# A change to a kernel

A Trainium2 kernel in Tile for eight cores. Each change is traced through the code before it is run; then its result is given, and at the end why.

## The reference

~~~python
import numpy as np
import jax
import jax.numpy as jnp
def _softmax(x, axis=-1):
    return jax.nn.softmax(x, axis=axis)
def _gelu(x):
    return jax.nn.gelu(x, approximate=True)
def _silu(x):
    return jax.nn.silu(x)
def _sigmoid(x):
    return jax.nn.sigmoid(x)
def _layernorm(x, axis=-1, eps=1e-05):
    m = jnp.mean(x, axis=axis, keepdims=True)
    v = jnp.var(x, axis=axis, keepdims=True)
    return (x - m) / jnp.sqrt(v + eps)
def _scatter_add(tgt, idx, src, axis=0):
    return tgt.at[idx].add(src)
def _segment_sum(src, seg, n):
    return jax.ops.segment_sum(src, seg, n)
kernel_name = 'mk_rec_standalone_d1_rec_r8_7edb0b'
def setup_float32(seed: int=0):
    np.random.seed(seed)
    _w = jnp.asarray
    def _rec_inputs():
        import jax
        import jax.numpy as jnp
        _rk = jax.random.key(0)
        r_x = -0.000520686 + 1.00062 * jax.random.normal(jax.random.fold_in(_rk, 1), (512, 2, 1024), jnp.float32)
        return r_x
    r_x = _rec_inputs()
    def _L0_rec_setup():
        import jax, jax.numpy as jnp
        import numpy as np
        B, L, D, F = (1024, 2, 1024, 4096)
        key = jax.random.key(0)
        k1, k2, k3 = jax.random.split(key, 3)
        scale = 1.0 / np.sqrt(D)
        x = jax.random.normal(k1, (B, L, D), dtype=jnp.float32)
        W_enc = jax.random.normal(k2, (L, D, F), dtype=jnp.float32) * scale
        b_enc = jnp.zeros((F,), dtype=jnp.float32)
        W_dec = jax.random.normal(k3, (L, F, D), dtype=jnp.float32) * scale
        b_dec = jnp.zeros((L, D), dtype=jnp.float32)
        return {'x': x, 'W_enc': W_enc, 'b_enc': b_enc, 'W_dec': W_dec, 'b_dec': b_dec}
    _L0_rec_all = _L0_rec_setup()
    _L0_rec_in = {k: v for k, v in _L0_rec_all.items() if k in ('W_enc', 'b_enc', 'W_dec', 'b_dec')}
    del _L0_rec_all
    return {'r_x': r_x, 'L0_rec_W_enc': _L0_rec_in['W_enc'], 'L0_rec_b_enc': _L0_rec_in['b_enc'], 'L0_rec_W_dec': _L0_rec_in['W_dec'], 'L0_rec_b_dec': _L0_rec_in['b_dec']}
def reference_float32(r_x, L0_rec_W_enc, L0_rec_b_enc, L0_rec_W_dec, L0_rec_b_dec):
    import jax
    import jax.numpy as jnp
    def _L0_rec_ref(x, W_enc, b_enc, W_dec, b_dec):
        import jax, jax.numpy as jnp
        import numpy as np
        B, L, D, F = (1024, 2, 1024, 4096)
        f = jax.nn.relu(jnp.einsum('bld,ldf->bf', x, W_enc) + b_enc)
        x_hat = jnp.einsum('bf,lfd->bld', f, W_dec) + b_dec
        return x_hat
    y = _L0_rec_ref(r_x, L0_rec_W_enc, L0_rec_b_enc, L0_rec_W_dec, L0_rec_b_dec)
    return y
_drawn_inputs = setup_float32
def setup_float32(seed=0):
    import zlib
    import numpy as np
    out = dict(_drawn_inputs(seed))
    spreads = {'L0_rec_b_enc': (0.0, 0.1), 'L0_rec_b_dec': (0.0, 0.1)}
    factors = {}
    for name, (base, spread) in spreads.items():
        noise = np.random.default_rng([zlib.crc32(name.encode()), seed]).standard_normal(out[name].shape)
        drawn = base * np.exp(spread * noise) if base else spread * noise
        out[name] = jnp.asarray(drawn.astype(out[name].dtype))
    for name, factor in factors.items():
        out[name] = (out[name] * factor).astype(out[name].dtype)
    return out
def setup_inputs():
    return {k: jnp.asarray(v).astype(jnp.bfloat16) for k, v in setup_float32(0).items()}
def reference(**inputs):
    out = reference_float32(**{k: v.astype(jnp.float32) for k, v in inputs.items()})
    return jax.tree.map(lambda v: v.astype(jnp.bfloat16), out)
~~~

## The kernel

This version passes the check below.

~~~python
from concourse import mybir
from concourse.libnrt import PhysicalAddress, logical_to_physical_core_id, get_dma_mask_from_physical
BF = mybir.dt.bfloat16
F32 = mybir.dt.float32
RELU = mybir.ActivationFunctionType.Relu
def input_shard_spec():
    c8 = ("core_a", "core_b", "hbm")
    return {
        "L0_rec_W_enc": (None, None, c8),
        "L0_rec_b_enc": (c8,),
        "L0_rec_W_dec": (None, None, c8),
        "L0_rec_b_dec": (None, c8),
    }
def first8(mask):
    bits = [i for i in range(16) if mask >> i & 1]
    assert len(bits) >= 8
    return sum(1 << i for i in bits[:8])
def kernel(tc, ins, outs):
    nc = tc.nc
    x = ins["r_x"].rearrange("b l d -> b (l d)")
    we = ins["L0_rec_W_enc"].rearrange("l d f -> (l d) f")
    be = ins["L0_rec_b_enc"]
    wd = ins["L0_rec_W_dec"].rearrange("l (r p c j) d -> c p (l r) (j d)", r=8, p=128, j=2)
    bd = ins["L0_rec_b_dec"]
    out = outs[0].rearrange("(t p) l d -> p t l d", p=128)
    with tc.sbuf_pool(name="sb", bufs=1) as sb, tc.psum_pool(name="ps", bufs=1) as ps:
        dummy = sb.tile([128, 512], BF, name="dummy")
        bes = sb.tile([128, 4], BF, name="bes")
        bef = sb.tile([128, 4], F32, name="bef")
        bds = sb.tile([128, 2, 128], BF, name="bds")
        fT = [[sb.tile([128, 256], BF, name=f"fT{h}_{j}") for j in range(4)] for h in range(2)]
        fA = [[sb.tile([128, 8, 256], BF, name=f"fA{h}_{j}") for j in range(4)] for h in range(2)]
        ORDER = [(0, 0), (1, 0), (0, 1), (1, 1), (2, 0), (3, 0), (2, 1), (3, 1)]
        o01 = sb.tile([128, 2, 8, 128], BF, name="o01")
        oA = [[o01[:, t] if t < 2 and l == 0 else sb.tile([128, 4 if t >= 2 and (t, l) != (3, 0) else 8, 128], BF, name=f"oA{t}_{l}")[:]
               for l in range(2)] for t in range(4)]
        part = [sb.tile([128, 2, 128], F32, name=f"part{t}") for t in range(4)]
        oL = {i: sb.tile([128, 4, 128], BF, name=f"oL{i}") for i in (4, 6, 7)}
        wds = [sb.tile([128, 2, 8, 2, 128], BF, name=f"wds{c}") for c in range(2)]
        pe = [[ps.tile([128, 256], F32, name=f"pe{h}_{j}") for j in range(4)] for h in range(2)]
        xT, W = {}, {}
        with tc.manual_schedule():
            nc.vector.memset(dummy[:], 0.0)
            def load_x(k0, nk, h0, nh):
                t = sb.tile([128, nk, 256 * nh], BF, name=f"xT{k0}_{h0}")
                nc.sync.dma_start_transpose(out=t[:], in_=x[256 * h0:256 * (h0 + nh), 128 * k0:128 * (k0 + nk)])
                for i in range(nk):
                    for h in range(nh):
                        xT[k0 + i, h0 + h] = t[:, i, 256 * h:256 * h + 256]
            def load_w(eng, k0, nk):
                t = sb.tile([128, nk, 512], BF, name=f"W{k0}")
                eng.dma_start(out=t[:], in_=we[k0 * 128:(k0 + nk) * 128, :].rearrange("(i p) f -> p i f", i=nk))
                for i in range(nk):
                    W[k0 + i] = t[:, i, :]
            def load_wd(eng, c, l, r0=0, nr=8):
                eng.dma_start(out=wds[c][:, l, r0:r0 + nr].rearrange("p r j d -> p r (j d)"),
                              in_=wd[c, :, l * 8 + r0:l * 8 + r0 + nr, :])
            S, A = nc.sync, nc.scalar
            load_x(0, 1, 0, 2)
            load_w(A, 0, 1)
            load_w(A, 1, 2)
            load_w(A, 3, 2)
            load_x(1, 2, 0, 2)
            load_x(3, 2, 0, 2)
            for k0, nk in ((5, 2), (7, 1)):
                load_x(k0, nk, 0, 2)
                load_w(S, k0, nk)
            xd = [sb.tile([128, 8, 256], BF, name=f"xd{h}") for h in range(2)]
            def load_xd(h):
                for i in range(4):
                    c0 = 1024 + 256 * i
                    S.dma_start(out=xd[h][32 * i:32 * i + 32, :, :],
                                in_=x[256 * h:256 * h + 256, c0:c0 + 256].rearrange("(b c) k -> c b k", c=32))
            load_xd(0)
            for i in range(0, 8, 2):
                t = sb.tile([128, 2, 512], BF, name=f"W{8 + i}")
                S.dma_start(out=t[:], in_=we[1024:2048, :].rearrange("(p j) f -> p j f", j=8)[:, i:i + 2, :])
                W[8 + i], W[9 + i] = t[:, 0, :], t[:, 1, :]
            load_xd(1)
            A.dma_start(out=bes[:], in_=be.rearrange("(p j) -> p j", j=4))
            S.dma_start(out=bds[:], in_=bd[:, :].partition_broadcast(128))
            load_wd(S, 0, 0)
            load_wd(S, 0, 1, 0, 4)
            load_wd(S, 0, 1, 4, 4)
            nc.vector.tensor_copy(bef[:], bes[:])
            for h in range(2):
                for j in range(8):
                    if (h, j) == (1, 0):
                        for q in range(2):
                            t = sb.tile([128, 128], BF, name=f"xT8_1{q}")
                            nc.vector.transpose(t[:], xd[1][:, 4 * q:4 * q + 4, 0:256:8])
                            xT[8, 1, q] = t[:]
                        continue
                    t = sb.tile([128, 256], BF, name=f"xT{8 + j}_{h}")
                    nc.vector.transpose(t[:], xd[h][:, :, j:256:8])
                    xT[8 + j, h] = t[:]
            for i in range(10):
                nc.tensor.matmul(pe[1][3][:], dummy[:, 0:128], dummy[:, 0:256], start=True, stop=True)
            def enc(k, h, js=range(4)):
                for j in js:
                    nc.tensor.matmul(pe[h][j][:], W[k][:, j:512:4], xT[k, h], start=(k == 0), stop=(k == 15))
            for k in range(8):
                enc(k, 0)
                enc(k, 1)
            for k in range(8, 13):
                enc(k, 0)
            for j in range(4):
                for k in range(13, 16):
                    enc(k, 0, [j])
            for q in range(2):
                for j in range(4):
                    nc.tensor.matmul(pe[1][j][:, 128 * q:128 * q + 128], W[8][:, j:512:4], xT[8, 1, q], start=False, stop=False)
            for k in range(9, 13):
                enc(k, 1)
            for j in range(4):
                for k in range(13, 16):
                    enc(k, 1, [j])
            acc0 = [pe[0][t][:].rearrange("p (l d) -> p l d", l=2) for t in range(4)]
            acc1 = [pe[1][0], pe[1][1], pe[1][2], pe[1][3], pe[0][0], pe[0][1], pe[0][2], pe[0][3], pe[1][0]]
            with tc.collective(replica_groups=[list(range(8))],
                               shared_outs=[f[:] for fh in fA for f in fh] + [o01[:]] + [oA[t][l] for t, l in ORDER[2:]] + [o[:] for o in oL.values()],
                               sems=18) as cc:
                def relu(h, j):
                    nc.scalar.activation(fT[h][j][:], pe[h][j][:], RELU, bias=bef[:, j:j + 1])
                done = cc.sems[17]
                far = {4: cc.sems[14], 6: cc.sems[15], 7: cc.sems[16]}
                early = far[7]
                bsem = {(0, 0): 0, (0, 1): 1, (0, 2): 2, (0, 3): 2, (1, 0): 3, (1, 1): 4, (1, 2): 5, (1, 3): 6}
                def bcast(h, j):
                    sem = cc.sems[bsem[h, j]]
                    inc = cc.remote_dma_broadcast_einops(fA[h][j][:], fT[h][j][:], remote_sem=sem, local_sem=done,
                                                         repeat="R p f -> S p R f")
                    if (h, j) == (0, 3):
                        cc.wait_inc(sem, 2 * inc, acquire=[fA[0][2][:], fA[0][3][:]])
                    elif (h, j) != (0, 2):
                        cc.wait_inc(sem, inc, acquire=[fA[h][j][:]])
                    if (h, j) != (1, 3):
                        sent(h, j)
                def sent(h, j, **kw):
                    cc.wait_inc(done, nc.gpsimd.remote_dma_broadcast_local_sem_inc, acquire_for_writing=[fT[h][j][:]], **kw)
                for j in range(4):
                    relu(0, j)
                relu(1, 0)
                load_wd(A, 1, 0)
                relu(1, 1)
                load_wd(A, 1, 1, 0, 4)
                load_wd(A, 1, 1, 4, 4)
                relu(1, 2)
                relu(1, 3)
                for h, j in ((0, 0), (0, 1), (1, 0), (1, 1), (0, 2), (0, 3), (1, 2)):
                    bcast(h, j)
                def dec0(t, j):
                    for r in range(8):
                        c = (t % 2) * 128
                        nc.tensor.matmul(acc0[t], fA[t // 2][j][:, r, c:c + 128], wds[0][:, :, r, j, :],
                                         start=(j == 0 and r == 0), stop=(j == 1 and r == 7))
                def fin0(t):
                    nc.vector.tensor_tensor(part[t][:], acc0[t], bds[:], mybir.AluOpType.add)
                def dec1(b, t, j, l, d0=0, d1=128):
                    for r in range(8):
                        c = (t % 2) * 128
                        nc.tensor.matmul(acc1[b][:, 0:d1 - d0], fA[t // 2][j][:, r, c:c + 128], wds[1][:, l, r, j - 2, d0:d1],
                                         start=(j == 2 and r == 0), stop=(j == 3 and r == 7))
                def fin1(b, t, l, d0=0, d1=128):
                    nc.vector.tensor_tensor(oA[t][l][:, 0, d0:d1], acc1[b][:, 0:d1 - d0], part[t][:, l, d0:d1], mybir.AluOpType.add)
                P, SP, ACT = mybir.EngineType.Pool, mybir.EngineType.SP, mybir.EngineType.Activation
                def store(eng, t, l, o, c0):
                    w = 128 * o.shape[1]
                    eng.dma_start(out=out[:, t, l, c0:c0 + w], in_=o.rearrange("p r d -> p (r d)"))
                def gather(pieces):
                    for arm in tc.SwitchCoreId([P, SP, ACT]):
                        lg = arm.logical
                        me, base = lg % 8, lg - lg % 8
                        phys = [logical_to_physical_core_id(base + r, arm.node_id_4) for r in range(8)]
                        pa0 = PhysicalAddress.from_phys(phys[0])
                        masks = [first8(get_dma_mask_from_physical(phys[r], phys[0])) for r in range(8)]
                        if 7 in pieces:
                            sent(1, 3, block_collective=me == 0)
                        for i in pieces:
                            t, l = ORDER[i]
                            o, split, sem = oA[t][l], i in far, cc.sems[6 + max(i, 1)]
                            ls = early if i in (0, 1, 7) else done
                            if me:
                                if split and me >= 4:
                                    o, sem = oL[i][:], far[i]
                                for d0, d1 in ((0, 64), (64, 128)) if i == 7 else ((0, 128),):
                                    cc.remote_dma(o[:, me % (4 if split else 8), d0:d1], oA[t][l][:, 0, d0:d1], remote_sem=sem, local_sem=ls,
                                                  pid=pa0.pnc, routing_id=pa0.rid, dma_engine_mask=masks[me])
                                if i < 6:
                                    cc.wait_inc(ls, 8, acquire_for_writing=[oA[t][l]])
                                elif i == 7:
                                    cc.wait_inc(done, 8, acquire_for_writing=[oA[2][1]], block_collective=True)
                                    cc.wait_inc(early, 16, acquire_for_writing=[oA[3][1]], block_collective=True)
                                continue
                            if i == 0:
                                continue
                            if i == 1:
                                cc.wait_inc(sem, 112, acquire=[o01[:]])
                                nc.sync.dma_start(out=out[:, 0:2, 0, :], in_=o01[:].rearrange("p t r d -> p t (r d)"))
                                continue
                            cc.wait_inc(sem, 8 * (7 if not split else 6 if i == 7 else 3), acquire=[o])
                            store(nc.scalar if i in (2, 6) else nc.sync, t, l, o, 0)
                            if split:
                                cc.wait_inc(far[i], 64 if i == 7 else 32, acquire=[oL[i][:]])
                                store(nc.sync, t, l, oL[i][:], 512)
                for h in range(2):
                    for j in range(2):
                        for t in (2 * h, 2 * h + 1):
                            dec0(t, j)
                    fin0(2 * h)
                    fin0(2 * h + 1)
                for i, (t, l) in enumerate(ORDER):
                    if i == 7:
                        for b, d in ((7, 0), (8, 64)):
                            dec1(b, t, 2, l, d, d + 64)
                            dec1(b, t, 3, l, d, d + 64)
                            fin1(b, t, l, d, d + 64)
                        break
                    if i == 4:
                        dec1(4, 2, 2, 0)
                        dec1(5, 3, 2, 0)
                    elif i != 5:
                        dec1(i, t, 2, l)
                    dec1(i, t, 3, l)
                    fin1(i, t, l)
                    if i == 1:
                        gather((0, 1))
                        bcast(1, 3)
                gather(range(2, 8))
~~~

## The check

Each version is built for the chip and then run in the instruction-level simulator with its race detector on. The run must end, and the outputs must be finite and agree with the reference within bounds. A version can fail by a data race, a semaphore race, a deadlock, NaN or inf, wrong values, a read of memory that it has not written, or a refusal by the build. The simulator fills memory that was never written with NaN and refuses most reads of bytes that still belong to an earlier tile. Tile gives a tile its slot at its first write; tiles of one tag take their slots in the order in which the code first writes them, while other ready work may be reordered; a deadlock over slots is found when the kernel is built.

## Change 1, to the kernel above

~~~diff
--- before.py
+++ after.py
@@ -31,6 +31,7 @@
         fT = [[sb.tile([128, 256], BF, name=f"fT{h}_{j}") for j in range(4)] for h in range(2)]
         fA = [[sb.tile([128, 8, 256], BF, name=f"fA{h}_{j}") for j in range(4)] for h in range(2)]
         ORDER = [(0, 0), (1, 0), (0, 1), (1, 1), (2, 0), (3, 0), (2, 1), (3, 1)]
+        scr = sb.tile([1, 1], BF, name="scr")
         o01 = sb.tile([128, 2, 8, 128], BF, name="o01")
         oA = [[o01[:, t] if t < 2 and l == 0 else sb.tile([128, 4 if t >= 2 and (t, l) != (3, 0) else 8, 128], BF, name=f"oA{t}_{l}")[:]
                for l in range(2)] for t in range(4)]
@@ -119,11 +120,11 @@
             acc1 = [pe[1][0], pe[1][1], pe[1][2], pe[1][3], pe[0][0], pe[0][1], pe[0][2], pe[0][3], pe[1][0]]
             with tc.collective(replica_groups=[list(range(8))],
                                shared_outs=[f[:] for fh in fA for f in fh] + [o01[:]] + [oA[t][l] for t, l in ORDER[2:]] + [o[:] for o in oL.values()],
-                               sems=18) as cc:
+                               sems=13) as cc:
                 def relu(h, j):
                     nc.scalar.activation(fT[h][j][:], pe[h][j][:], RELU, bias=bef[:, j:j + 1])
-                done = cc.sems[17]
-                far = {4: cc.sems[14], 6: cc.sems[15], 7: cc.sems[16]}
+                done = cc.sems[12]
+                far = {4: cc.sems[4], 6: cc.sems[10], 7: cc.sems[11]}
                 early = far[7]
                 bsem = {(0, 0): 0, (0, 1): 1, (0, 2): 2, (0, 3): 2, (1, 0): 3, (1, 1): 4, (1, 2): 5, (1, 3): 6}
                 def bcast(h, j):
@@ -178,7 +179,7 @@
                             sent(1, 3, block_collective=me == 0)
                         for i in pieces:
                             t, l = ORDER[i]
-                            o, split, sem = oA[t][l], i in far, cc.sems[6 + max(i, 1)]
+                            o, split, sem = oA[t][l], i in far, cc.sems[(7, 7, 8, 9, 0, 1, 2, 3)[i]]
                             ls = early if i in (0, 1, 7) else done
                             if me:
                                 if split and me >= 4:
@@ -195,6 +196,7 @@
                             if i == 0:
                                 continue
                             if i == 1:
+                                nc.gpsimd.tensor_copy(scr[:], o01[0:1, 1, 0, 0:1])
                                 cc.wait_inc(sem, 112, acquire=[o01[:]])
                                 nc.sync.dma_start(out=out[:, 0:2, 0, :], in_=o01[:].rearrange("p t r d -> p t (r d)"))
                                 continue
~~~

### Trace

1. Hunks in the diff's order.
 - `scr`: a new [1, 1] bf16 SBUF tile.
 - `sems=18` becomes `sems=13`; `done` moves 17→12, `far` moves {14, 15, 16}→{4, 10, 11}, and `early` follows `far[7]` to 11.
 - Gather semaphores for pieces 0..7 change from 7, 7, 8, 9, 10, 11, 12, 13 to 7, 7, 8, 9, 0, 1, 2, 3.
 - Core 0's arm at piece 1 gains `nc.gpsimd.tensor_copy(scr[:], o01[0:1, 1, 0, 0:1])` before the 112 wait.

2. Indices. The broadcasts use 0..6, the gathers 7, 8, 9 and 0..3, far 4, 10, 11, and `done` 12. The maximum is 12, inside 13. The new overlaps are 0 with piece 4, 1 with piece 5, 2 with piece 6, 3 with piece 7, and 4 with far[4]. Sems 5 and 6 remain broadcast-only, and `done` overlaps none of these.

3. Can a sender's piece 4 increment reach core 0's sem 0 before core 0 has met its (0,0) wait? Sender 1 issues `cc.remote_dma` from `oA[2][0]`, which `fin1(4, 2, 0)` writes. That needs `dec1(4, 2, 3, 0)`, absent by name because the i=4 branch runs `dec1(4, 2, 2, 0)` and the common line then `dec1(i, t, 3, l)`. It reads `fA[1][3][:, r]` for r = 0..7, so r = 0 comes from core 0's `bcast(1, 3)`. The sender acquires that through sem 6.
 Core 0 writes `bcast(1, 3)` after `gather((0, 1))`, and that after seven broadcasts with waits on 0, 1, 3, 4, 2 (as 2*inc) and 5. If these waits sit on Pool, its queue is strict FIFO by the Trainium skill (PSUM page), so all precede the last broadcast. Sem 0 closes on that chain.

4. Where `wait_inc` puts its wait is not printed. Suppose it sat with the reader on TensorE instead: would the order still hold? The new copy reads `oA[1][0]` slot 0, written by `fin1(1, 1, 0)`. That follows `dec1(1, ...)`, which the code places on TensorE after every `dec0`. The `dec0` calls read fA[0][0], fA[0][1], fA[1][0], fA[1][1], and `dec1` for t = 0, 1 reads fA[0][2], fA[0][3]. These are exactly the tiles of sems 0, 1, 3, 4 and 2. Core 0 Pool therefore cannot reach `bcast(1, 3)` until those consumers have run. Both placements give the same ordering.

5. The other reuses, with counts on core 0. Piece 5, sem 1: seven senders at 8, wait 56. Piece 6, sem 2: senders 1..3, wait 24; senders 4..7 give sem 10 32. Piece 7, sem 3: two halves from three senders, wait 48; four senders give sem 11 64. Piece 4: sem 0 takes 24 and far sem 4 takes 32. Each sender's pieces 5, 6 and 7 also depend on fA[1][3], so step 3's chain covers them. Sem 2's earlier 2*inc covers both (0,2) and (0,3), and is fully consumed.

6. Can `early`, sem 11, mix local and remote counts? On senders it is a local semaphore: pieces 0 and 1 wait 8 each, and piece 7's halves are awaited with 16. On core 0 `if me:` is false, so of the sends' counts it only receives the remote 64. One core never has both uses.

7. Does the copy race with arriving remote data? It reads partition 0, t = 1, slot 0, column 0. Senders write `o[:, me % 8]` with me = 1..7, so slots 1..7. Slot 0 is written locally by `fin1(1, 1, 0)`, before the gather in code and tracked by the framework as a read after write. Bytes are disjoint and already written.

8. Is the operand legal? Both sides are [1, 1] bf16 in SBUF on GpSimd, no PSUM; Pool is among the arm's engines. `scr` is written once and never read, so no reader can find it unwritten. Growth is one padded slot; no sum is needed.

9. Could the copy hang core 0? It waits for `fin1(1)`, which needs the first six broadcasts in fA[0][*], fA[1][0] and fA[1][1]. Every core issues those before its gather, and none waits for core 0's `bcast(1, 3)` to do so. TensorE work before `fin1(1)` does not touch fA[1][2] or fA[1][3]. The following 112 wait already needs the peers' corresponding results. No cycle.

10. No fault was found. The riskiest access is the remote increment of sems 0..4 by pieces 4..7, closed by `dec1(i, t, 3, l)` reading core 0's share of `fA[1][3]`, sent only after the waits and the new copy. What remains open is the builder's own bookkeeping of a semaphore reused across arms, which the printed lines do not show. The forecast is a pass.

Verdict before the run: it passes the check (chance of passing: 80 in 100).

### Result

The version passed the check.

## Why change 1 passed

A near version failed with a semaphore race:

~~~text
concourse.bass_interp.WorkerRaceCondition: Worker process crashed during simulation: 1 (exit code 1)
Worker 1 raised bass_rust.SemaphoreRace: core 7 (I-2565) increments semaphore 105:collective_4_88 from 16 to 24 and is ordered neither after PE (I-22230)'s wait for it >= 16 nor after core 1 (I-390) (incremented it to 2), core 5 (I-390) (incremented it to 4), core 3 (I-390) (incremented it to 6), core 4 (I-390) (incremented it to 8), core 2 (I-390) (incremented it to 10), core 6 (I-390) (incremented it to 12), core 7 (I-390) (incremented it to 14), core 0 (I-390) (incremented it to 16), which that wait counted: on hardware it may land first and be what that wait saw instead.
~~~

From that version to this one:

~~~diff
--- before.py
+++ after.py
@@ -32,4 +32,5 @@
         fA = [[sb.tile([128, 8, 256], BF, name=f"fA{h}_{j}") for j in range(4)] for h in range(2)]
         ORDER = [(0, 0), (1, 0), (0, 1), (1, 1), (2, 0), (3, 0), (2, 1), (3, 1)]
+        scr = sb.tile([1, 1], BF, name="scr")
         o01 = sb.tile([128, 2, 8, 128], BF, name="o01")
         oA = [[o01[:, t] if t < 2 and l == 0 else sb.tile([128, 4 if t >= 2 and (t, l) != (3, 0) else 8, 128], BF, name=f"oA{t}_{l}")[:]
@@ -196,4 +197,5 @@
                                 continue
                             if i == 1:
+                                nc.gpsimd.tensor_copy(scr[:], o01[0:1, 1, 0, 0:1])
                                 cc.wait_inc(sem, 112, acquire=[o01[:]])
                                 nc.sync.dma_start(out=out[:, 0:2, 0, :], in_=o01[:].rearrange("p t r d -> p t (r d)"))
~~~

The weakest place is sem 4, which now counts `bcast(1, 1)` (8 cores × 2 = 16) and then, on core 0, piece 4's far half (cores 4..7, 8 each = 32). The rule comes from the tools: a default `cc.wait_inc` executes nothing, and this core's later accesses of the acquired buffer wait, here TensorE's reads in `dec0(2, 1)` and `dec0(3, 1)`. Pool therefore has to be tied to those reads, or to the increments that their wait counted.

The tie is `nc.gpsimd.tensor_copy(scr[:], o01[0:1, 1, 0, 0:1])`. It reads what `fin1(1, 1, 0)` wrote, and that follows `dec1(1, 1, 3, 0)`, which stands after every `dec0` on TensorE. Core 0 issues `bcast(1, 3)` behind the copy. A peer's piece 4 needs `dec1(4, 2, 3, 0)`, which reads core 0's slice of `fA[1][3]`.

The near version lacks the copy. Its message shows the gap: core 7 takes `collective_4` from 16 to 24, ordered neither after PE's wait for 16 nor after the increments which that wait counted. The message does not name the send, but in the printed code core 7's only +8 on sem 4 is its piece 4 far half. Sems 0 to 3 are covered by the same chain, since the first reader of each, which carries the wait, also precedes `fin1(1, 1, 0)` (for sem 2 it is `dec1(0, 0, 2, 0)`). The first kernel used sem 14 for this half, so nothing was shared. No chip run.

The trace in hindsight. Step 4 decided it: with the wait on TensorE, the copy makes Pool follow `fin1(1, 1, 0)`, hence the first reader of each of sems 0 to 4, which is where TensorE waits. Its "until those consumers have run" claims too much: `dec1` for pieces 2 and 3 reads `fA[0][2]` and `fA[0][3]` again after `fin1(1, 1, 0)`, but sem 2 has been waited for by then.

Step 3 rested on a guess: "If these waits sit on Pool". They do not; without `block_collective` they hold no engine, so its "Sem 0 closes on that chain" lacked support until step 4. Step 4's "Both placements give the same ordering" hides that the copy alone supplies it. Step 10's "sent only after the waits and the new copy" misleads in "the waits": none runs on Pool, and TensorE's waits on sems 0 to 4 come before `bcast(1, 3)` only through the copy.

The counts in step 5 recount correctly: 56, 24 + 32, 48 + 64, 24 + 32. The pass settles, in the simulator only, step 10's doubt about slots reused across arms.

To carry over. When a collective semaphore is reused, find an executed instruction that orders the later senders after the first count's readers, or after the increments that count took in; a default `cc.wait_inc` written earlier on the page does not by itself hold back a later send that does not touch the buffer it acquires.
